# A change to a kernel

A Trainium2 kernel in Tile. Each change is traced through the code before it is run; then its result is given, and at the end why.

## The inputs

From the reference program:

~~~python
kernel_name = 'mk_prb_d2_jaxref_r8_4bf721'
~~~

The reference program's inputs, by name, type and shape:

~~~text
L0_attn_x: float32 [2, 1024, 512]
L0_attn_Wqkv: float32 [512, 384]
L0_attn_bqkv: float32 [384]
L0_attn_Wo: float32 [128, 512]
L0_attn_bo: float32 [512]
L0_ffn_W_res: float32 [16, 512]
L0_ffn_W_pre: float32 [4, 512]
L0_ffn_W_post: float32 [4, 512]
L0_ffn_H_res_base: float32 [4, 4]
L0_ffn_H_pre_base: float32 [4]
L0_ffn_H_post_base: float32 [4]
L0_ffn_gate: float32 [1]
L0_ffn_W_branch: float32 [128, 128]
L1_attn_Wq: float32 [4096, 512]
L1_attn_Wk_down: float32 [256, 512]
L1_attn_Wv_down: float32 [256, 512]
L1_attn_Wk_up: float32 [1024, 256]
L1_attn_Wv_up: float32 [1024, 256]
L1_attn_Wo: float32 [512, 4096]
L1_ffn_weight: float32 [512, 512]
L1_ffn_lora_A: float32 [8, 512, 16]
L1_ffn_lora_B: float32 [8, 16, 512]
L1_ffn_gw1: float32 [32, 512]
L1_ffn_gb1: float32 [32]
L1_ffn_ln_gamma: float32 [32]
L1_ffn_ln_beta: float32 [32]
L1_ffn_gw2: float32 [8, 32]
L1_ffn_gb2: float32 [8]
~~~

## The kernel

This version passes the check below. Parts that the changes do not touch are left out, as marked.

~~~python
import itertools
import math
from contextlib import ExitStack
import concourse.bass as bass
import concourse.tile as tile
from concourse import mybir
from concourse._compat import with_exitstack
F16 = mybir.dt.float16
F32 = mybir.dt.float32
AF = mybir.ActivationFunctionType
ALU = mybir.AluOpType
AX = mybir.AxisListType
PSUM = bass.MemoryType.PSUM
P = 128
S = 1024
NB = 2
NT = S // P
H = 512
NC = H // P
NH = 32
NG = 8
NEG = -1e+30
CAPACITY = 768.0
LN_EPS = 1e-5
RMS_EPS = 1.1920929e-07
FB, HB, PB, LB, XB, WB = 4, 3, 3, 3, 4, 5
QR = 32
NR = P // QR
LG = ((0, 1, 2, 3), (4, 5, 6, 7))
MP = (1, 3, 6, 7)
NP = (1, 3, 5, 7)
LP = ((0, 1, 2, 4, 5, 6, 7), (0,))
F0 = (((0, 1, 2, 3), (4, 5, 6, 7)), (range(0, 8),))
FP = ((0, 2, 0, 2, 0, 2, 0, 2), (1, 1, 1, 1, 1, 1, 1, 1))
X1 = 4
SH = 4
SK0, SKN, MX0, MXN, LN1 = 1, 116, 122, 74, 198
G0, G1, GL, WT, LX, LA = 16, 200, 3, 220, 231, 240
AVD, WOD = 5, 10
KVN, QN, QNN, QH = 19, 18, 24, 1
FW, FF = 212, 221
BS, BP, BV = 4, 3, 1
CQ, CV = (0, 1), (1, 0)
PSCALE = 16384.0
@with_exitstack
def tile_model(ctx: ExitStack, tc: tile.TileContext, out: bass.AP, a: dict):
    nc = tc.nc
    V, A, G = nc.vector, nc.scalar, nc.gpsimd
    const = ctx.enter_context(tc.tile_pool(name="const", bufs=1))
    sb = ctx.enter_context(tc.tile_pool(name="sb", bufs=2))
    ps = ctx.enter_context(tc.tile_pool(name="ps", bufs=2, space=PSUM))
    count = [0]
    def T(tag, shape, dt=F32, bufs=None):
        count[0] += 1
        kw = {} if bufs is None else {"bufs": bufs}
        return sb.tile(shape, dt, tag=tag, name=f"{tag}_{count[0]}", **kw)
    def C(name, shape, dt=F32):
        return const.tile(shape, dt, tag=name, name=name)
    def PP(shape=(P, 512)):
        count[0] += 1
        return ps.tile(list(shape), F32, tag="pp", name=f"pp_{count[0]}", bufs=BP)
    def bc(ap, axis, n):
        return ap.unsqueeze(axis).to_broadcast(
            [*ap.shape[:axis], n, *ap.shape[axis:]])
    PASSES = ((0, 0), (0, 1), (1, 0))
    def mm3(dst, pairs):
        n = len(pairs)
        for i, (lhs, rhs) in enumerate(pairs):
            for j, (l, r) in enumerate(PASSES):
                nc.tensor.matmul(dst, lhs(l), rhs(r),
                                 start=(i == 0 and j == 0),
                                 stop=(i == n - 1 and j == 2))
    def split_pool(stage, hl_hi, hl_lo, scale):
        G.tensor_scalar(stage, stage, scale, 1.0, ALU.mult, ALU.mult)
        G.tensor_scalar(hl_hi, stage, 1.0, 1.0, ALU.mult, ALU.mult)
        G.tensor_tensor(hl_lo, stage, hl_hi, ALU.subtract)
    def split_dve(src, hl_hi, hl_lo, scale):
        V.tensor_scalar(hl_hi, src, scale, None, ALU.mult)
        V.scalar_tensor_tensor(hl_lo, src, scale, hl_hi, ALU.mult, ALU.subtract)
    def evac(src, hl_hi, hl_lo, scale):
        A.activation(hl_hi, src, AF.Copy, scale=scale)
        return V.scalar_tensor_tensor(hl_lo, src, scale, hl_hi, ALU.mult, ALU.subtract)
# ... lines 83 to 93 left out
    acc = {}
    def load_x(b):
        for t in range(NT):
            acc[b, t] = C(f"acc{b}_{t}", [P, H])
            nc.sync.dma_start(acc[b, t], a["x"][(b * NT + t) * P:(b * NT + t + 1) * P, :])
# ... lines 99 to 101 left out
    def part0(*shape):
        n = math.prod(shape)
        v = w0[:, cut[0]:cut[0] + n]
        cut[0] += n
        return v
# ... lines 107 to 128 left out
    gs = C("gs", [P, 2])
    def split_w0a():
        evac(st_v[:, :, 128:152], wv0[:, :, 0, 128:152], wv0[:, :, 1, 128:152], 256.0)
        evac(st_v[:, :, 0:128], wv0[:, :, 0, 0:128], wv0[:, :, 1, 0:128], 8.0)
    def split_w0b():
        evac(st_qk, wqk0[:, :, 0, :], wqk0[:, :, 1, :], 8.0)
        A.activation(bqkv, bqkv, AF.Copy, scale=32.0)
        split_pool(st_o[:, 0:P], wb0[:, 0], wb0[:, 1], 32.0)
        split_pool(st_o[:, P:], wo0[:, 0], wo0[:, 1], 32.0)
        split_pool(bo_st, bo[:, 0], bo[:, 1], 32.0)
        A.activation(gs[:, 1:2], gate, AF.Exp, scale=-1.0)
        V.tensor_scalar(gs[:, 0:1], gs[:, 1:2], 1.0, 4.0, ALU.add, ALU.mult)
        V.reciprocal(gs[:, 0:1], gs[:, 0:1])
        V.tensor_tensor(gs[:, 1:2], gs[:, 1:2], gs[:, 0:1], ALU.mult)
    last_pool, last_row, last_T = [None], [None], [None]
    last_hi, last_lo, last_hm = [None], [None], [None]
    def after(*insts):
        st = ExitStack()
        for i in insts:
            st.enter_context(tc.issue_after(i.ins))
        return st
    def rsqrt(y, ve, tag):
        t = T(tag, list(ve.shape), bufs=2)
        A.activation(t, ve, AF.Ln)
        A.activation(y, t, AF.Exp, scale=-0.5)
        V.tensor_tensor(t, y, y, ALU.mult)
        V.tensor_tensor(t, t, ve, ALU.mult)
        V.tensor_scalar(t, t, -0.5, 1.5, ALU.mult, ALU.add)
        V.tensor_tensor(y, y, t, ALU.mult)
    def layernorm(b, tag):
        mv = C(f"mv{tag}{b}", [P, NT, 2])
        rs = C(f"rs{tag}{b}", [P, 3, NT])
        return mv, rs
    def layernorm_tiles(b, mv, rs, ts):
        ve = T("ve", [P, NT], bufs=2)
        sl = slice(ts[0], ts[-1] + 1)
        for t in ts:
            st = T("bnst", [P, 6], bufs=2)
            V.bn_stats(st, acc[b, t])
            V.bn_aggr(mv[:, t, :], st)
        V.tensor_scalar(ve[:, sl], mv[:, sl, 1], LN_EPS, None, ALU.add)
        rsqrt(rs[:, 0, sl], ve[:, sl], "rs")
        V.tensor_scalar(rs[:, 2, sl], rs[:, 0, sl], 4.0, None, ALU.mult)
        V.scalar_tensor_tensor(rs[:, 1, sl], mv[:, sl, 0], -1.0, rs[:, 2, sl],
                               ALU.mult, ALU.mult)
    def normed_T(b, mv, rs, t, dst, pool, tags=(("f2k", FB), ("h2k", HB))):
        xn = T(tags[0][0], [P, NC, P], bufs=tags[0][1])
        xf = xn.rearrange("p c d -> p (c d)")
        hl = T(tags[1][0], [P, NC, 2, P], F16, bufs=tags[1][1])
        if pool == 2:
            A.activation(xf, acc[b, t], AF.Identity, scale=rs[:, 2, t:t + 1], bias=rs[:, 1, t:t + 1])
        elif pool:
            G.tensor_scalar(xf, acc[b, t], rs[:, 2, t:t + 1], rs[:, 1, t:t + 1], ALU.mult, ALU.add)
        else:
            V.tensor_scalar(xf, acc[b, t], rs[:, 2, t:t + 1], rs[:, 1, t:t + 1], ALU.mult, ALU.add)
        last_hi[0] = A.activation(hl[:, :, 0, :], xn, AF.Copy)
        eng = G if pool else V
        lo = eng.tensor_tensor(hl[:, :, 1, :], xn, hl[:, :, 0, :], ALU.subtract)
        (last_pool if pool else last_lo)[0] = lo
        last_T[0] = nc.sync.dma_start_transpose(dst, hl.rearrange("p c l d -> p (c l d)"))
    def proj_T(w, xT, half):
        p = PP()
        sl = slice(4 * half, 4 * half + 4)
        mm3(p, [(lambda l, c=c: w(c, l), lambda r, c=c: xT[:, sl, 2 * c + r, :])
                for c in range(NC)])
        return p
    def rows_scores(q, K, W):
        pieces = [(0, W)] if W <= 512 else [(0, W // 2), (W // 2, W // 2)]
        got = []
        for o, w in pieces:
            count[0] += 1
            pt = ps.tile([P, 512], F32, tag="s", name=f"s_{count[0]}", bufs=BS)
            mm3(pt[:, :w], [(q, lambda r: K[:, r, o:o + w])])
            got.append((o, w, pt))
        return got
    def rows_exp(pieces, causal, scale):
        W = pieces[-1][0] + pieces[-1][1]
        Pm = T("P", [P, S], bufs=PB)
        nm = T("nm", [P, 2], bufs=4)
        last = None
        for k, (o, w, pt) in enumerate(pieces):
            first = 1.0e30 if last is None else last
            if causal and o + w == W:
                last_row[0] = V.tensor_tensor_reduce(Pm[:, o:o + w], pt[:, :w], mask[:, 512 - w:],
                                       -scale, first, ALU.add, ALU.min,
                                       nm[:, k:k + 1])
            else:
                last_row[0] = V.tensor_scalar(Pm[:, o:o + w], pt[:, :w], -scale, first,
                                ALU.mult, ALU.min, accum_out=nm[:, k:k + 1])
            last = nm[:, k:k + 1]
# ... lines 219 to 222 left out
    def rows_pad(W):
        n = -(-W // P)
        hl = T("Phl", [P, 2 * S], F16, bufs=LB)[:, :2 * n * P].rearrange("p (l k) -> p l k", l=2)
        if W < n * P:
            G.memset(hl[:, :, W:], 0.0)
        return hl
    def rows_hi(Pm, r, W, pool, hl):
        V.reciprocal(r[:, 1:2], r[:, 0:1])
        A.activation(r[:, 1:2], r[:, 1:2], AF.Copy, scale=PSCALE)
        if pool:
            A.activation(Pm[:, :W], Pm[:, :W], AF.Copy, scale=r[:, 1:2])
            A.activation(hl[:, 0, :W], Pm[:, :W], AF.Copy)
        else:
            A.activation(hl[:, 0, :W], Pm[:, :W], AF.Copy, scale=r[:, 1:2])
    def rows_lo(Pm, r, W, pool, hl, dst):
        if pool:
            G.tensor_tensor(hl[:, 1, :W], Pm[:, :W], hl[:, 0, :W], ALU.subtract)
        else:
            V.scalar_tensor_tensor(hl[:, 1, :W], Pm[:, :W], r[:, 1:2], hl[:, 0, :W],
                                   ALU.mult, ALU.subtract)
        nc.sync.dma_start_transpose(dst, hl.rearrange("p l k -> p (l k)"))
    pending = []
    def row_step(q=None, K=None, W=None, causal=None, scale=None, dst=None, pool=None):
        if q is not None:
            pieces = rows_scores(q, K, W)
        old = None
        if pending:
            old = pending.pop()
            rows_hi(*old[:5])
        if q is not None:
            pending.append((*rows_exp(pieces, causal, scale), pool, rows_pad(W), dst))
        if old:
            rows_lo(*old)
    def out_tile():
        count[0] += 1
        return ps.tile([P, 512], F32, tag="av", name=f"av_{count[0]}", bufs=BV)
    def attn_out(p, Vh, PT, nj):
        for j in range(nj):
            for k, (l, r) in enumerate(PASSES):
                nc.tensor.matmul(p, Vh(j, l), PT(r * nj + j),
                                 start=(j == 0 and k == 0),
                                 stop=(j == nj - 1 and k == 2))
    SC0 = 1.0 / (math.sqrt(128.0) * 1024.0)
    logit, Hm, sk = {}, {}, {}
    def front0(b):
        mv, rs = layernorm(b, "a")
        xT = T("xT", [P, NT, 2 * NC, P], F16, bufs=1)
        for ts in F0[b]:
            layernorm_tiles(b, mv, rs, ts)
            for t in ts:
                if b == 0:
                    tags = ("wq", 4), (("h2k", HB), ("wo", WB))[t % 2]
                    normed_T(b, mv, rs, t, xT[:, t], FP[b][t], tags)
                    if t == X1:
                        with tc.issue_after(last_T[0].ins):
                            load_x(1)
                else:
                    normed_T(b, mv, rs, t, xT[:, t], FP[b][t])
            if b == 0 and ts[0] == 0:
                split_w0a()
        lead = [x[0] for x in (last_pool, last_hi, last_lo)]
        ms = T("rms", [P, NT], bufs=2)
        V.tensor_tensor(ms, rs[:, 0], rs[:, 0], ALU.mult)
        V.tensor_tensor(ms, ms, mv[:, :, 1], ALU.mult)
        V.tensor_scalar(ms, ms, RMS_EPS, None, ALU.add)
        rf = T("rf", [P, NT], bufs=2)
        rsqrt(rf, ms, "rs")
        V.tensor_scalar(rf, rf, 1.0 / 1024.0, None, ALU.mult)
        lg = C(f"lg{b}", [P, NT, 24])
        Vh = T("V", [P, NT, 2, P], F16, bufs=2)
        for t in range(NT):
            p = PP()
            mm3(p[:, :152], [(lambda l, c=c: xT[:, t, 2 * c + l, :],
                              lambda r, c=c: wv0[:, c, r, :]) for c in range(NC)])
            V.scalar_tensor_tensor(lg[:, t, :], p[:, 128:152], rf[:, t:t + 1], base24,
                                   ALU.mult, ALU.add)
            if CV[b]:
                vf = T("y", [P, P], bufs=1)
                A.activation(vf, p[:, 0:128], AF.Copy)
                A.activation(Vh[:, t, 0, :], vf, AF.Copy)
                G.tensor_tensor(Vh[:, t, 1, :], vf, Vh[:, t, 0, :], ALU.subtract)
            else:
                evac(p[:, 0:128], Vh[:, t, 0, :], Vh[:, t, 1, :], 1.0)
        logit[b] = lg
        hh = C(f"hh{b}", [P, NT, 2, 4])
        l4 = lg[:, :, 16:24].rearrange("p t (k n) -> p t k n", k=2)
        mx = T("hmx", [P, NT, 2], bufs=1)
        V.tensor_reduce(mx, l4, AX.X, ALU.max)
        V.tensor_tensor(hh, l4, bc(mx, 3, 4), ALU.subtract)
        A.activation(hh, hh, AF.Exp)
        V.tensor_reduce(mx, hh, AX.X, ALU.add)
        V.reciprocal(mx, mx)
        V.tensor_tensor(hh, hh, bc(mx, 3, 4), ALU.mult)
        V.tensor_scalar(hh[:, :, 1, :], hh[:, :, 1, :], 1.0 / 128.0, None, ALU.mult)
        if b == 0:
            with after(*lead):
                split_w0b()
        Q = T("Q", [P, 2, S], F16, bufs=2)
        K = T("K", [P, 2, S], F16, bufs=2)
        for half in range(2):
            sl = slice(512 * half, 512 * half + 512)
            for k, dst in ((0, Q), (1, K)):
                p = proj_T(lambda c, l: wqk0[:, c, l, k * P:(k + 1) * P], xT, half)
                if CQ[b]:
                    qf = T("f2k", [P, 512], bufs=FB)
                    A.activation(qf, p, AF.Identity, bias=bqkv[:, k:k + 1])
                    A.activation(dst[:, 0, sl], qf, AF.Copy)
                    G.tensor_tensor(dst[:, 1, sl], qf, dst[:, 0, sl], ALU.subtract)
                    continue
                A.activation(dst[:, 0, sl], p, AF.Identity, bias=bqkv[:, k:k + 1])
                V.scalar_tensor_tensor(dst[:, 1, sl], p, bqkv[:, k:k + 1],
                                       dst[:, 0, sl], ALU.add, ALU.subtract)
        return Q, K, Vh, xT, hh, rs
    def branch0(b, xT, hh):
        y4s = []
        for t in range(NT):
            p = PP((P, 4, P))
            for n in range(4):
                mm3(p[:, n], [(lambda l: xT[:, t, 2 * n + l, :], lambda r: wb0[:, r, :])])
            y4 = T("wq", [P, 4, P], bufs=4)
            for n in range(4):
                A.activation(y4[:, n], p[:, n], AF.Copy, scale=hh[:, t, 0, n:n + 1])
            G.tensor_tensor(y4[:, 0:2], y4[:, 0:2], y4[:, 2:4], ALU.add)
            y = T("ysum", [P, P], bufs=8)
            G.tensor_tensor(y, y4[:, 0], y4[:, 1], ALU.add)
            y4s.append(y)
        return y4s
    def branch0_add(b, t, y4, hh):
        y = y4
        y4 = T("f2k", [P, 4, P], bufs=FB)
        G.tensor_tensor(y4, bc(y, 1, 4), bc(hh[:, t, 1, :], 2, P), ALU.mult)
        af = acc[b, t]
        G.tensor_tensor(af, af, y4.rearrange("p i c -> p (i c)"), ALU.add)
    def attn0_rows(b, half, Q, K):
        PTs = []
        for i in range(4 * half, 4 * half + 4):
            if i % 2 == 0:
                PTs.append(T("PT", [P, 2 * NT, 2, P], F16, bufs=3))
            row_step(lambda l: Q[:, l, i * P:(i + 1) * P], K, S, False, SC0, PTs[-1][:, :, i % 2],
                     i in LP[b])
        row_step()
        return PTs
    def attn0_out(b, half, Vh, PTs):
        p = out_tile()
        for k in range(2):
            attn_out(p[:, 256 * k:256 * k + 256], lambda j, l: Vh[:, j, l, :],
                     lambda n: PTs[k][:, n].rearrange("p a b -> p (a b)"), NT)
        ao = T("f2k", [P, 512], bufs=FB)
        bv = bqkv[:, 2:3]
        A.activation(ao, p, AF.Identity, bias=bv, scale=1.0 / PSCALE)
        hl = T("wo", [P, 2, 512], F16, bufs=WB)
        A.activation(hl[:, 0], ao, AF.Copy)
        G.tensor_tensor(hl[:, 1], ao, hl[:, 0], ALU.subtract)
        for q in range(4):
            t = 4 * half + q
            p = PP()
            for r in range(2):
                nc.tensor.matmul(p, row, bo[:, r], start=(r == 0), stop=False)
            for k, (l, r) in enumerate(PASSES):
                nc.tensor.matmul(p, hl[:, l, q * P:(q + 1) * P], wo0[:, r, :],
                                 start=False, stop=(k == 2))
            V.scalar_tensor_tensor(acc[b, t], p, 1.0 / 1024.0, acc[b, t], ALU.mult, ALU.add)
    def sinkhorn(b, lg, lo=0, hi=NT):
        ts = slice(lo, hi)
        if (b, 0) not in sk:
            for k, n in enumerate((16, 16, 16, 4, 4, 8)):
                sk[b, k] = T(f"sk{k}", [P, NT, n], bufs=1)
            Hm[b] = C(f"Hm{b}", [P, NT, 4, 4])
        Z, Kt, M = [sk[b, k][:, ts].rearrange("p t (i j) -> p t i j", j=4) for k in range(3)]
        aa, bb = sk[b, 3][:, ts], sk[b, 4][:, ts]
        h2 = sk[b, 5][:, ts].rearrange("p t (i j) -> p t i j", j=2)
        Hb = Hm[b][:, ts]
        f2 = lambda x: x.rearrange("p t i j -> p (t i) j")
        f1 = lambda x: x.rearrange("p t i -> p (t i)")
        cols = lambda x: x.rearrange("p t i j -> p t j i")
        def over_i(x):
            return bc(x, 2, 4)
        def over_j(x):
            return bc(f1(x), 2, 4)
        V.tensor_scalar(Z.rearrange("p t i j -> p t (i j)"), lg[:, ts, 0:16], 10.0, None, ALU.mult)
        yield
        V.tensor_reduce(aa, Z, AX.X, ALU.max)
        V.tensor_tensor(f2(Z), f2(Z), over_j(aa), ALU.subtract)
        A.activation(M, Z, AF.Exp)
        V.tensor_reduce(aa, M, AX.X, ALU.add)
        A.activation(aa, aa, AF.Ln)
        V.tensor_tensor(f2(Z), f2(Z), over_j(aa), ALU.subtract)
        V.tensor_reduce(bb, cols(Z), AX.X, ALU.max)
        V.tensor_tensor(Z, Z, over_i(bb), ALU.subtract)
        A.activation(M, Z, AF.Exp)
        V.tensor_reduce(bb, cols(M), AX.X, ALU.add)
        A.activation(bb, bb, AF.Ln)
        V.tensor_tensor(Z, Z, over_i(bb), ALU.subtract)
        A.activation(Kt, Z, AF.Exp)
        yield
        def sums(d, x, rows):
            if b == 0:
                V.tensor_reduce(d, x if rows else cols(x), AX.X, ALU.add)
            elif rows:
                G.tensor_tensor(h2, x[:, :, :, 0:2], x[:, :, :, 2:4], ALU.add)
                G.tensor_tensor(d, h2[:, :, :, 0], h2[:, :, :, 1], ALU.add)
            else:
                h3 = h2.rearrange("p t i j -> p t (i j)").rearrange("p t (k j) -> p t k j", k=2)
                G.tensor_tensor(h3, x[:, :, 0:2, :], x[:, :, 2:4, :], ALU.add)
                G.tensor_tensor(d, h3[:, :, 0, :], h3[:, :, 1, :], ALU.add)
            V.reciprocal(d, d)
        E = V if b == 0 else G
        x = Kt
        for it in range(1, 50):
            if x is not Kt:
                E.tensor_tensor(M, Kt, over_i(bb), ALU.mult)
            sums(aa, x, True)
            x = M
            if b == 0:
                yield
            E.tensor_tensor(f2(M), f2(Kt), over_j(aa), ALU.mult)
            sums(bb, M, False)
            if it == 25:
                A.activation(aa, aa, AF.Ln)
                A.activation(bb, bb, AF.Ln)
                V.tensor_tensor(f2(Z), f2(Z), over_j(aa), ALU.add)
                V.tensor_tensor(Z, Z, over_i(bb), ALU.add)
                A.activation(Kt, Z, AF.Exp)
                x = Kt
            yield
        V.tensor_tensor(M, M, over_i(bb), ALU.mult)
        V.tensor_scalar(Hb, M, gs[:, 0:1], None, ALU.mult)
        for n in range(4):
            last_hm[0] = V.tensor_scalar(Hb[:, :, n, n], Hb[:, :, n, n], gs[:, 1:2], None, ALU.add)
    def mix0_units(b, t, rs, pool):
        got = {}
        def load():
            xr = got["xr"] = T("xr", [P, H], bufs=XB)
            with after(t0):
                nc.sync.dma_start(xr, a["x"][(b * NT + t) * P:(b * NT + t + 1) * P, :])
            with tc.issue_after(p0.ins):
                G.tensor_scalar(xr, xr, rs[:, 2, t:t + 1], rs[:, 1, t:t + 1], ALU.mult, ALU.add)
        def stream(j):
            xj = got["xr"][:, j * P:(j + 1) * P]
            if pool:
                m = T("f2k", [P, H], bufs=FB)
                for i in range(NC):
                    A.activation(m[:, i * P:(i + 1) * P], xj, AF.Copy, scale=Hm[b][:, t, i, j:j + 1])
                G.tensor_tensor(acc[b, t], acc[b, t], m, ALU.add)
                return
            for i in range(NC):
                d = acc[b, t][:, i * P:(i + 1) * P]
                V.scalar_tensor_tensor(d, xj, Hm[b][:, t, i, j:j + 1], d, ALU.mult, ALU.add)
        return [load] + [lambda j=j: stream(j) for j in range(NC)]
    def mix0(b, t, rs, pool):
        for f in mix0_units(b, t, rs, pool):
            f()
    SC1 = 1.0 / (math.sqrt(128.0) * 128.0)
    xT1, cmp, last_lat = {}, {}, [None]
    def lat_weights():
        wl = T("PT", [P, 4, 2, NC, P], F16, bufs=3)
        for mc in range(4):
            st = T("f2k", [P, NC, P], bufs=FB)
            nc.gpsimd.dma_start(st, a["Wlat"][mc])
            split_pool(st, wl[:, mc, 0], wl[:, mc, 1], 32.0)
        return wl
    def lat_block(b, wl, th):
        return proj_T(lambda c, l: wl[:, l, c, :], xT1[b], th)
    def lat_evac(b, mc, th, p):
        cm = cmp[b]
        for hh in range(2):
            h = 2 * mc + hh
            for par in range(2):
                src = p[hh * 64:hh * 64 + 64, :].rearrange("p (m a e) -> p e a m", a=4, e=2)[:, par]
                dst = cm[par * 64:par * 64 + 64, :, :, h * P + 64 * th:h * P + 64 * th + 64]
                last_lat[0] = evac(src, dst[:, :, 0, :], dst[:, :, 1, :], 0.125)
    def latents(b, wl=None):
        cmp[b] = T("cmp", [P, NC, 2, S], F16, bufs=1)
        if wl is not None:
            for th in range(2):
                for mc in range(4):
                    lat_evac(b, mc, th, lat_block(b, wl[:, mc], th))
    def lat_w(mc):
        st = T("f2k", [P, NC, P], bufs=FB)
        nc.gpsimd.dma_start(st, a["Wlat"][mc])
        w1 = T("h2k", [P, 2, NC, P], F16, bufs=HB)
        split_pool(st, w1[:, 0], w1[:, 1], 32.0)
        return w1
    def load_w(tag, src, scale, bufs):
        st = T("f2k", [P, 512], bufs=FB)
        nc.gpsimd.dma_start(st, src)
        hl = T(tag, [P, 2, 512], F16, bufs=bufs)
        split_pool(st, hl[:, 0], hl[:, 1], scale)
        return hl
    def kv(b, g):
        got = {}
        def load():
            w = load_w(*(("wo",) if g + b == 0 else ("h2k",)), a["Wup"][g], 32.0, HB if g + b else WB)
            got["w"] = w.rearrange("p l (s c d) -> p l s c d", s=2, c=2)
            got["K"] = T("K", [P, 2, S], F16, bufs=2)
            got["V"] = T("V", [P, 2, NT, P], F16, bufs=2)
        def keys(half):
            w, K, cm = got["w"], got["K"], cmp[b]
            sl = slice(512 * half, 512 * half + 512)
            p = PP()
            mm3(p, [(lambda l, c=c: w[:, l, 0, c, :],
                     lambda r, c=c: cm[:, c, r, sl]) for c in range(2)])
            evac(p, K[:, 0, sl], K[:, 1, sl], 1.0 / 64.0)
        def values(half):
            w, Vh, cm = got["w"], got["V"], cmp[b]
            p = PP((P, 4, P))
            for q in range(4):
                t = 4 * half + q
                mm3(p[:, q], [(lambda l, c=c: cm[:, 2 + c, l, t * P:(t + 1) * P],
                               lambda r, c=c: w[:, r, 1, c, :]) for c in range(2)])
            sl = slice(4 * half, 4 * half + 4)
            evac(p, Vh[:, 0, sl], Vh[:, 1, sl], 1.0 / 64.0)
        fs = [load] + [lambda f=f, h=h: f(h) for f in (keys, values) for h in range(2)]
        return got, fs
    def qproj(b, w, Q, hh, half):
        p = proj_T(lambda c, l: w[:, l, c, :], xT1[b], half)
        evac(p.rearrange("p (b q) -> p b q", q=QR), Q[:, 0, :, hh, :], Q[:, 1, :, hh, :], 0.125)
    def wo_block(b, t, ao, wos, last):
        p = PP()
        mm3(p, [(lambda l, h=h: ao[:, l, h, :],
                 lambda r, h=h: wos[h][:, r, :]) for h in range(4)])
        V.scalar_tensor_tensor(acc[b, t], p, 1.0 / 256.0, acc[b, t], ALU.mult, ALU.add)
        if last:
            nc.scalar.dma_start(out[(b * NT + t) * P:(b * NT + t + 1) * P, :], acc[b, t])
    def group_av(Vh, PT, c, k, p):
        attn_out(p.rearrange("p (h b q) -> p b h q", h=4, q=QR)[:, 2 * k:2 * k + 2].rearrange(
                     "p b h q -> p h b q"), lambda j, l: Vh[:, l, j, :],
                 lambda n: PT[:, n].rearrange("p b (h q) -> p h b q", q=QR), c + 1)
        if k == 0:
            return None
        ao = T("ao", [P, 2, 4, P], F16, bufs=2)
        hi, lo = [ao[:, l].rearrange("p h q -> p (h q)") for l in range(2)]
        evac(p, hi, lo, 1.0 / PSCALE)
        return ao
    qw = {}
    def load_q(g, hh):
        n = 4 * (g % NG) + hh
        qw[g, hh] = load_w("wq", a["Wq"][n], 32.0, 4).rearrange("p l (c d) -> p l c d", c=NC)
    def layer1_attn(kv0, start, extra):
        N, NS = NB * NG, S // QR
        fill = {}
        def at(g, s, f):
            g, s = g + s // NS, s % NS
            fill.setdefault((g, s), []).append(f)
        kvs, Qs, PTs, avs, aos, wos = [{} for _ in range(6)]
        def q_unit(g, u):
            half, hh = divmod(u, 4)
            if hh == 0:
                Qs[g, half] = T("Q", [P, 2, NS // 2, 4, QR], F16, bufs=2)
            qproj(g // NG, qw[g, hh], Qs[g, half], hh, half)
        def load_wo(g, hh):
            n = 4 * (g % NG) + hh
            wos[g, hh] = load_w("wo", a["WoT"][n * P:(n + 1) * P, :], 32.0, WB)
        def av(g, c, k):
            if k == 0:
                avs[g, c] = out_tile()
            aos[g, c] = group_av(kvs[g]["V"], PTs[g, 2 * c + k], c, k, avs[g, c])
        def wo(g, c):
            wo_block(g // NG, c, aos[g, c], [wos[g, h] for h in range(4)], g % NG == NG - 1)
        kvs[0], fs = kv0
        for f in fs[1:]:
            f()
        for u in range(4):
            q_unit(0, u)
        start()
        for hh in range(4):
            load_wo(0, hh)
        for g in range(N):
            if g + 1 < N:
                new = (g + 1) % NG == 0
                kvs[g + 1], fs = kv((g + 1) // NG, (g + 1) % NG)
                for k, f in enumerate(fs):
                    at(g, KVN + 2 * k if new else 1 + 4 * k, f)
                for hh in range(4):
                    at(g, 6 + 4 * hh, lambda g=g, hh=hh: load_q(g + 1, hh))
                for u in range(4):
                    at(g, QNN + 2 * u if new else QN + 4 * u, lambda g=g, u=u: q_unit(g + 1, u))
                for hh in range(4):
                    at(g, 34 + 2 * hh, lambda g=g, hh=hh: load_wo(g + 1, hh))
            for u in range(4):
                at(g, QH + (1 if (g + 1) % NG == 0 else 3) * u, lambda g=g, u=u: q_unit(g, 4 + u))
            for c in range(NT):
                for k in range(2):
                    at(g, 4 * c + 2 * k + AVD, lambda g=g, c=c, k=k: av(g, c, k))
                at(g, 4 * c + WOD, lambda g=g, c=c: wo(g, c))
        for k, fs in extra.items():
# ... lines 609 to 624 left out
    def gating_w():
        st = T("f2k", [P, NC, 32], bufs=FB)
        nc.gpsimd.dma_start(st, a["gw1T"])
        hl = C("gw1", [P, NC, 2, 32], F16)
        split_dve(st, hl[:, :, 0, :], hl[:, :, 1, :], 32.0)
        return hl
    def gating_h(h, t, gw1, xt):
        p = PP()[:, :32]
        mm3(p, [(lambda l, c=c: xt[:, 2 * c + l, :],
                 lambda r, c=c: gw1[:, c, r, :]) for c in range(NC)])
        V.scalar_tensor_tensor(h[:, t], p, 1.0 / 128.0, gb1, ALU.mult, ALU.add)
# ... lines 636 to 638 left out
        rs = T("grs", [P, NT], bufs=1)
# ... lines 640 to 698 left out
    def ffn_w():
        w = T("cmp", [P, 6, 2, H], F16, bufs=1)
        parts = [(a["WmT"][c * P:(c + 1) * P, :], 64.0) for c in range(NC)]
        parts += [(a["loraA"], 4.0), (a["loraB"], 16.0)]
        for k, (src, scale) in enumerate(parts):
            st = T("f2k", [P, H], bufs=FB)
            nc.gpsimd.dma_start(st, src)
            split_pool(st, w[:, k, 0], w[:, k, 1], scale)
            ffw["ABCDEF"[k]] = w[:, k]
    def ffn_block(b, t):
        xT = xT1[b]
        pa = PP()
        la = ffw["E"].rearrange("p l (c d) -> p l c d", c=NC)
        mm3(pa[:, :P], [(lambda l, c=c: xT[:, t, 2 * c + l, :],
                         lambda r, c=c: la[:, r, c, :]) for c in range(NC)])
        tw = T("tw", [P, 8, 16], bufs=1)
        V.scalar_tensor_tensor(tw, pa[:, :P].rearrange("p (e r) -> p e r", r=16), 1.0 / 16.0,
                               bc(wts[b][:, t, :], 2, 16), ALU.mult, ALU.mult)
        hl = T("twhl", [P, 2, P], F16, bufs=1)
        split_dve(tw.rearrange("p e r -> p (e r)"), hl[:, 0], hl[:, 1], 1.0)
        tT = T("twT", [P, 2, P], F16, bufs=1)
        nc.sync.dma_start_transpose(tT, hl.rearrange("p l d -> p (l d)"))
        p = PP()
        mm3(p, [(lambda l, c=c: xT[:, t, 2 * c + l, :],
                 lambda r, c=c: ffw["ABCD"[c]][:, r, :]) for c in range(NC)]
            + [(lambda l: tT[:, l, :], lambda r: ffw["F"][:, r, :])])
        V.scalar_tensor_tensor(acc[b, t], p, 1.0 / 256.0, acc[b, t], ALU.mult, ALU.add)
    f0, ln1 = {}, {}
    f0[0] = front0(0)
    p0, t0 = last_pool[0], last_T[0]
    for _ in itertools.zip_longest(*[sinkhorn(0, logit[0], lo, lo + SH)
                                     for lo in range(0, NT, SH)]):
        pass
    hm0 = last_hm[0]
    with tc.issue_after(last_pool[0].ins):
        wl = lat_weights()
    y4s = branch0(0, *f0[0][3:5])
    for t in range(NT):
        branch0_add(0, t, y4s[t], f0[0][4])
    for half in range(2):
        attn0_out(0, half, f0[0][2], attn0_rows(0, half, *f0[0][:2]))
    f0[1] = front0(1)
    y4s = branch0(1, *f0[1][3:5])
    def attn0_1():
        for half in range(2):
            with after(hm0):
                PT = attn0_rows(1, half, *f0[1][:2])
            attn0_out(1, half, f0[1][2], PT)
    def new_xT(b):
        xT1[b] = T("xT", [P, NT, 2 * NC, P], F16, bufs=1)
    def xT_tile(b, t, pool):
        normed_T(b, *ln1[b], t, xT1[b][:, t], pool)
    def tile_of(b, t):
        d = T("h2k", [P, 2 * NC, P], F16, bufs=HB)
        normed_T(b, *ln1[b], t, d, True, (("f2k", FB), ("xr", XB)))
        return d
    for hh in range(4):
        load_q(0, hh)
    kv0 = kv(0, 0)
    kv0[1][0]()
    new_xT(0)
    ln1[0] = layernorm(0, "b")
    for k, ts in enumerate(LG):
        for t in ts:
            mix0(0, t, f0[0][5], t in MP)
        layernorm_tiles(0, *ln1[0], ts)
        for t in ts:
            xT_tile(0, t, t in NP)
    latents(0, wl)
    gw1 = gating_w()
    chain = sinkhorn(1, logit[1])
    with tc.issue_after(last_lat[0].ins):
        next(chain)
    def late_norm():
        ln1[1] = layernorm(1, "b")
        layernorm_tiles(1, *ln1[1], range(NT))
    extra = {}
    def put(h, s, f):
        s += NT * h
        extra.setdefault((s // (S // QR), s % (S // QR)), []).append(f)
    def chain_step():
        with tc.issue_after(last_row[0].ins):
            next(chain, None)
    for k in range(51):
        put(0, SK0 + k * SKN // 51, chain_step)
    for t in range(NT):
        for k, f in enumerate(mix0_units(1, t, f0[1][5], True)):
            put(0, MX0 + MXN * (4 * t + max(k - 1, 0)) // 32, f)
    for t in range(NT):
        put(1, 2 * t, lambda t=t: branch0_add(1, t, y4s[t], f0[1][4]))
    hs, gates, dts, lw = {}, {}, {}, {}
    def gate_start(b):
        hs[b] = T("xr", [P, NT, 32], bufs=XB)
        gates[b] = gating(b, hs[b])
    def gate_step(b):
        next(gates[b], None)
    for b, s in ((0, G0), (1, G1)):
        put(0, s, lambda b=b: gate_start(b))
        for t in range(NT):
            if b == 0:
                put(0, s + t, lambda t=t: gating_h(hs[0], t, gw1, xT1[0][:, t]))
            else:
                put(0, s + t, lambda t=t: dts.update({t: tile_of(1, t)}))
                put(0, s + t + GL, lambda t=t: gating_h(hs[1], t, gw1, dts[t]))
        for k in range(10):
            put(0, s + NT + GL + k, lambda b=b: gate_step(b))
    put(0, LN1, late_norm)
    put(0, WT, weights_of)
    put(0, LX, lambda: new_xT(1))
    for t in range(NT):
        put(0, LX + t, lambda t=t: xT_tile(1, t, t % 2 == 1))
    def lat_unit(mc, th):
        if mc + th == 0:
            latents(1)
        lat_evac(1, mc, th, lat_block(1, lw[mc], th))
    for mc in range(4):
        put(0, LA + 2 * mc - 4, lambda mc=mc: lw.update({mc: lat_w(mc)}))
        for th in range(2):
            put(0, LA + 2 * mc + th, lambda mc=mc, th=th: lat_unit(mc, th))
    put(0, FW, ffn_w)
    put(58, 2, ffn_w)
    for t in range(NT):
        put(0, FF + t, lambda t=t: ffn_block(0, t))
        put(60, 2 * t, lambda t=t: ffn_block(1, t))
    layer1_attn(kv0, attn0_1, extra)
def kernel(**inputs):
    import numpy as np
    import concourse.bacc as bacc
    from concourse.bass_utils import run_bass_kernel_spmd
    g = {k: np.asarray(v) for k, v in inputs.items()}
    c = np.ascontiguousarray
    kd = g["L1_attn_Wk_down"].reshape(NG, 32, H)
    vd = g["L1_attn_Wv_down"].reshape(NG, 32, H)
    lat = np.concatenate([kd, vd], axis=1).reshape(4, P, NC, P)
    res = np.concatenate([g["L0_ffn_W_res"], g["L0_ffn_W_pre"], g["L0_ffn_W_post"]]).T
    up = np.stack([g["L1_attn_Wk_up"].reshape(NG, P, 2, P),
                   g["L1_attn_Wv_up"].reshape(NG, P, 2, P)])
    arrays = {
        "x": g["L0_attn_x"].reshape(NB * S, H),
        "Wvr": np.concatenate([g["L0_attn_Wqkv"][:, 256:384], res], axis=1)
        .reshape(NC, P, 152).transpose(1, 0, 2).reshape(P, -1),
        "Wqk": g["L0_attn_Wqkv"][:, 0:256].reshape(NC, P, 256).transpose(1, 0, 2).reshape(P, -1),
        "bqkv": g["L0_attn_bqkv"].reshape(3, P).T,
        "Wbo": np.concatenate([g["L0_ffn_W_branch"], g["L0_attn_Wo"]], axis=1),
        "bo": g["L0_attn_bo"],
        "consts": np.concatenate([g[n].reshape(-1) for n in (
            "L0_ffn_H_res_base", "L0_ffn_H_pre_base", "L0_ffn_H_post_base", "L0_ffn_gate",
            "L1_ffn_gb1", "L1_ffn_ln_gamma", "L1_ffn_ln_beta", "L1_ffn_gb2", "L1_ffn_gw2")]),
        "Wq": g["L1_attn_Wq"].reshape(NH, P, NC, P).transpose(0, 3, 2, 1).reshape(NH, P, H),
        "Wlat": lat.transpose(0, 3, 2, 1),
        "Wup": up.transpose(1, 4, 0, 3, 2).reshape(NG, P, H),
        "WoT": g["L1_attn_Wo"].T,
        "WmT": g["L1_ffn_weight"].T,
        "loraA": g["L1_ffn_lora_A"].transpose(1, 0, 2).reshape(NC, P, P).transpose(1, 0, 2).reshape(P, H),
        "loraB": g["L1_ffn_lora_B"].reshape(P, H),
        "gw1T": g["L1_ffn_gw1"].reshape(32, NC, P).transpose(2, 1, 0),
    }
    nc = bacc.Bacc("TRN2", target_bir_lowering=False, num_devices=1)
    feed, aps = {}, {}
    for name, v in arrays.items():
        feed[f"in_{name}"] = c(v)
        aps[name] = nc.dram_tensor(f"in_{name}", feed[f"in_{name}"].shape, F32,
                                   kind="ExternalInput").ap()
    out = nc.dram_tensor("out_0", (NB * S, H), F32, kind="ExternalOutput").ap()
    with tile.TileContext(nc, schedule_with_timeline_sim=True) as tc:
        tile_model(tc, out, aps)
    r = run_bass_kernel_spmd(nc, [feed], core_ids=[0])
    return r.results[0]["out_0"].reshape(NB, S, H)
~~~

## The check

Each version is built for the chip and then run in the instruction-level simulator with its race detector on. The run must end, and the outputs must be finite and agree with the reference within bounds. A version can fail by a data race, a semaphore race, a deadlock, NaN or inf, wrong values, a read of memory that it has not written, or a refusal by the build. The simulator fills memory that was never written with NaN and refuses most reads of bytes that still belong to an earlier tile. Tile gives a tile its slot at its first write; tiles of one tag take their slots in the order in which the code first writes them, while other ready work may be reordered; a deadlock over slots is found when the kernel is built.

## Change 1, to the kernel above

~~~diff
--- before.py
+++ after.py
@@ -28,19 +28,19 @@
 NR = P // QR
 LG = ((0, 1, 2, 3), (4, 5, 6, 7))
 MP = (1, 3, 6, 7)
-NP = (1, 3, 5, 7)
+NP = (2, 2, 2, 2, 0, 2, 0, 2)
 LP = ((0, 1, 2, 4, 5, 6, 7), (0,))
 F0 = (((0, 1, 2, 3), (4, 5, 6, 7)), (range(0, 8),))
-FP = ((0, 2, 0, 2, 0, 2, 0, 2), (1, 1, 1, 1, 1, 1, 1, 1))
-X1 = 4
-SH = 4
+FP = ((0, 2, 0, 2, 0, 2, 0, 2), (2, 2, 2, 2, 2, 2, 2, 2))
+X1 = 7
+CA, CB, CC = 5, 1, 2
 SK0, SKN, MX0, MXN, LN1 = 1, 116, 122, 74, 198
 G0, G1, GL, WT, LX, LA = 16, 200, 3, 220, 231, 240
 AVD, WOD = 5, 10
 KVN, QN, QNN, QH = 19, 18, 24, 1
 FW, FF = 212, 221
 BS, BP, BV = 4, 3, 1
-CQ, CV = (0, 1), (1, 0)
+CQ, CV = (0, 1), (0, 0)
 PSCALE = 16384.0
 @with_exitstack
 def tile_model(ctx: ExitStack, tc: tile.TileContext, out: bass.AP, a: dict):
@@ -192,12 +192,14 @@
         mm3(p, [(lambda l, c=c: w(c, l), lambda r, c=c: xT[:, sl, 2 * c + r, :])
                 for c in range(NC)])
         return p
+    def srow():
+        count[0] += 1
+        return ps.tile([P, 512], F32, tag="s", name=f"s_{count[0]}", bufs=BS)
     def rows_scores(q, K, W):
         pieces = [(0, W)] if W <= 512 else [(0, W // 2), (W // 2, W // 2)]
         got = []
         for o, w in pieces:
-            count[0] += 1
-            pt = ps.tile([P, 512], F32, tag="s", name=f"s_{count[0]}", bufs=BS)
+            pt = srow()
             mm3(pt[:, :w], [(q, lambda r: K[:, r, o:o + w])])
             got.append((o, w, pt))
         return got
@@ -264,7 +266,7 @@
                                  stop=(j == nj - 1 and k == 2))
     SC0 = 1.0 / (math.sqrt(128.0) * 1024.0)
     logit, Hm, sk = {}, {}, {}
-    def front0(b):
+    def front0(b, between=lambda: None):
         mv, rs = layernorm(b, "a")
         xT = T("xT", [P, NT, 2 * NC, P], F16, bufs=1)
         for ts in F0[b]:
@@ -278,6 +280,7 @@
                             load_x(1)
                 else:
                     normed_T(b, mv, rs, t, xT[:, t], FP[b][t])
+                    between()
             if b == 0 and ts[0] == 0:
                 split_w0a()
         lead = [x[0] for x in (last_pool, last_hi, last_lo)]
@@ -291,7 +294,7 @@
         lg = C(f"lg{b}", [P, NT, 24])
         Vh = T("V", [P, NT, 2, P], F16, bufs=2)
         for t in range(NT):
-            p = PP()
+            p = PP() if t % 2 or b else srow()
             mm3(p[:, :152], [(lambda l, c=c: xT[:, t, 2 * c + l, :],
                               lambda r, c=c: wv0[:, c, r, :]) for c in range(NC)])
             V.scalar_tensor_tensor(lg[:, t, :], p[:, 128:152], rf[:, t:t + 1], base24,
@@ -303,6 +306,7 @@
                 G.tensor_tensor(Vh[:, t, 1, :], vf, Vh[:, t, 0, :], ALU.subtract)
             else:
                 evac(p[:, 0:128], Vh[:, t, 0, :], Vh[:, t, 1, :], 1.0)
+            between()
         logit[b] = lg
         hh = C(f"hh{b}", [P, NT, 2, 4])
         l4 = lg[:, :, 16:24].rearrange("p t (k n) -> p t k n", k=2)
@@ -333,7 +337,7 @@
                 V.scalar_tensor_tensor(dst[:, 1, sl], p, bqkv[:, k:k + 1],
                                        dst[:, 0, sl], ALU.add, ALU.subtract)
         return Q, K, Vh, xT, hh, rs
-    def branch0(b, xT, hh):
+    def branch0(b, xT, hh, between):
         y4s = []
         for t in range(NT):
             p = PP((P, 4, P))
@@ -343,9 +347,12 @@
             for n in range(4):
                 A.activation(y4[:, n], p[:, n], AF.Copy, scale=hh[:, t, 0, n:n + 1])
             G.tensor_tensor(y4[:, 0:2], y4[:, 0:2], y4[:, 2:4], ALU.add)
-            y = T("ysum", [P, P], bufs=8)
+            if b == 0 and t % 4 == 0:
+                ya = T("ao", [P, 4, P], bufs=2)
+            y = T("ysum", [P, P], bufs=8) if b else ya[:, t % 4]
             G.tensor_tensor(y, y4[:, 0], y4[:, 1], ALU.add)
             y4s.append(y)
+            between()
         return y4s
     def branch0_add(b, t, y4, hh):
         y = y4
@@ -353,13 +360,14 @@
         G.tensor_tensor(y4, bc(y, 1, 4), bc(hh[:, t, 1, :], 2, P), ALU.mult)
         af = acc[b, t]
         G.tensor_tensor(af, af, y4.rearrange("p i c -> p (i c)"), ALU.add)
-    def attn0_rows(b, half, Q, K):
+    def attn0_rows(b, half, Q, K, between=lambda: None):
         PTs = []
         for i in range(4 * half, 4 * half + 4):
             if i % 2 == 0:
                 PTs.append(T("PT", [P, 2 * NT, 2, P], F16, bufs=3))
             row_step(lambda l: Q[:, l, i * P:(i + 1) * P], K, S, False, SC0, PTs[-1][:, :, i % 2],
                      i in LP[b])
+            between()
         row_step()
         return PTs
     def attn0_out(b, half, Vh, PTs):
@@ -382,16 +390,13 @@
                 nc.tensor.matmul(p, hl[:, l, q * P:(q + 1) * P], wo0[:, r, :],
                                  start=False, stop=(k == 2))
             V.scalar_tensor_tensor(acc[b, t], p, 1.0 / 1024.0, acc[b, t], ALU.mult, ALU.add)
-    def sinkhorn(b, lg, lo=0, hi=NT):
-        ts = slice(lo, hi)
-        if (b, 0) not in sk:
-            for k, n in enumerate((16, 16, 16, 4, 4, 8)):
+    def sinkhorn(b, lg):
+        for k, n in enumerate((16, 16, 16, 4, 4, 8)):
+            if b == 1 or k not in (1, 5):
                 sk[b, k] = T(f"sk{k}", [P, NT, n], bufs=1)
-            Hm[b] = C(f"Hm{b}", [P, NT, 4, 4])
-        Z, Kt, M = [sk[b, k][:, ts].rearrange("p t (i j) -> p t i j", j=4) for k in range(3)]
-        aa, bb = sk[b, 3][:, ts], sk[b, 4][:, ts]
-        h2 = sk[b, 5][:, ts].rearrange("p t (i j) -> p t i j", j=2)
-        Hb = Hm[b][:, ts]
+        Hb = Hm[b] = C(f"Hm{b}", [P, NT, 4, 4])
+        Z, M = [sk[b, k].rearrange("p t (i j) -> p t i j", j=4) for k in (0, 2)]
+        aa, bb = sk[b, 3], sk[b, 4]
         f2 = lambda x: x.rearrange("p t i j -> p (t i) j")
         f1 = lambda x: x.rearrange("p t i -> p (t i)")
         cols = lambda x: x.rearrange("p t i j -> p t j i")
@@ -399,7 +404,7 @@
             return bc(x, 2, 4)
         def over_j(x):
             return bc(f1(x), 2, 4)
-        V.tensor_scalar(Z.rearrange("p t i j -> p t (i j)"), lg[:, ts, 0:16], 10.0, None, ALU.mult)
+        V.tensor_scalar(Z.rearrange("p t i j -> p t (i j)"), lg[:, :, 0:16], 10.0, None, ALU.mult)
         yield
         V.tensor_reduce(aa, Z, AX.X, ALU.max)
         V.tensor_tensor(f2(Z), f2(Z), over_j(aa), ALU.subtract)
@@ -413,30 +418,55 @@
         V.tensor_reduce(bb, cols(M), AX.X, ALU.add)
         A.activation(bb, bb, AF.Ln)
         V.tensor_tensor(Z, Z, over_i(bb), ALU.subtract)
+        chain = chain_dve if b == 0 else chain_pool
+        yield from chain(b, Z, M, aa, bb, over_i, over_j, f2)
+        V.tensor_scalar(Hb, M, gs[:, 0:1], None, ALU.mult)
+        for n in range(4):
+            last_hm[0] = V.tensor_scalar(Hb[:, :, n, n], Hb[:, :, n, n], gs[:, 1:2], None, ALU.add)
+    def chain_pool(b, Z, M, aa, bb, over_i, over_j, f2):
+        Kt = sk[b, 1].rearrange("p t (i j) -> p t i j", j=4)
+        h2 = sk[b, 5].rearrange("p t (i j) -> p t i j", j=2)
+        h3 = h2.rearrange("p t i j -> p t (i j)").rearrange("p t (k j) -> p t k j", k=2)
         A.activation(Kt, Z, AF.Exp)
+        x = Kt
         yield
-        def sums(d, x, rows):
-            if b == 0:
-                V.tensor_reduce(d, x if rows else cols(x), AX.X, ALU.add)
-            elif rows:
-                G.tensor_tensor(h2, x[:, :, :, 0:2], x[:, :, :, 2:4], ALU.add)
-                G.tensor_tensor(d, h2[:, :, :, 0], h2[:, :, :, 1], ALU.add)
-            else:
-                h3 = h2.rearrange("p t i j -> p t (i j)").rearrange("p t (k j) -> p t k j", k=2)
-                G.tensor_tensor(h3, x[:, :, 0:2, :], x[:, :, 2:4, :], ALU.add)
-                G.tensor_tensor(d, h3[:, :, 0, :], h3[:, :, 1, :], ALU.add)
-            V.reciprocal(d, d)
-        E = V if b == 0 else G
-        x = Kt
         for it in range(1, 50):
             if x is not Kt:
-                E.tensor_tensor(M, Kt, over_i(bb), ALU.mult)
-            sums(aa, x, True)
+                G.tensor_tensor(M, Kt, over_i(bb), ALU.mult)
+            G.tensor_tensor(h2, x[:, :, :, 0:2], x[:, :, :, 2:4], ALU.add)
+            G.tensor_tensor(aa, h2[:, :, :, 0], h2[:, :, :, 1], ALU.add)
             x = M
-            if b == 0:
-                yield
-            E.tensor_tensor(f2(M), f2(Kt), over_j(aa), ALU.mult)
-            sums(bb, M, False)
+            yield
+            V.reciprocal(aa, aa)
+            G.tensor_tensor(f2(M), f2(Kt), over_j(aa), ALU.mult)
+            G.tensor_tensor(h3, x[:, :, 0:2, :], x[:, :, 2:4, :], ALU.add)
+            G.tensor_tensor(bb, h3[:, :, 0, :], h3[:, :, 1, :], ALU.add)
+            yield
+            V.reciprocal(bb, bb)
+            if it == 25:
+                A.activation(aa, aa, AF.Ln)
+                A.activation(bb, bb, AF.Ln)
+                V.tensor_tensor(f2(Z), f2(Z), over_j(aa), ALU.add)
+                V.tensor_tensor(Z, Z, over_i(bb), ALU.add)
+                A.activation(Kt, Z, AF.Exp)
+                x = Kt
+        V.tensor_tensor(M, M, over_i(bb), ALU.mult)
+    def chain_dve(b, Z, M, aa, bb, over_i, over_j, f2):
+        cols = M.rearrange("p t i j -> p t j i")
+        Kt = srow()[:, :NT * 16].rearrange("p (t i j) -> p t i j", i=4, j=4)
+        A.activation(Kt, Z, AF.Exp)
+        x = Kt
+        yield
+        for it in range(1, 50):
+            if x is not Kt:
+                V.tensor_tensor(M, Kt, over_i(bb), ALU.mult)
+            V.tensor_reduce(aa, x, AX.X, ALU.add)
+            V.reciprocal(aa, aa)
+            x = M
+            yield
+            V.tensor_tensor(f2(M), f2(Kt), over_j(aa), ALU.mult)
+            V.tensor_reduce(bb, cols, AX.X, ALU.add)
+            V.reciprocal(bb, bb)
             if it == 25:
                 A.activation(aa, aa, AF.Ln)
                 A.activation(bb, bb, AF.Ln)
@@ -446,32 +476,35 @@
                 x = Kt
             yield
         V.tensor_tensor(M, M, over_i(bb), ALU.mult)
-        V.tensor_scalar(Hb, M, gs[:, 0:1], None, ALU.mult)
-        for n in range(4):
-            last_hm[0] = V.tensor_scalar(Hb[:, :, n, n], Hb[:, :, n, n], gs[:, 1:2], None, ALU.add)
-    def mix0_units(b, t, rs, pool):
+    def mix0_units(b, t, rs, pool, y=None, hh=None):
         got = {}
         def load():
             xr = got["xr"] = T("xr", [P, H], bufs=XB)
             with after(t0):
                 nc.sync.dma_start(xr, a["x"][(b * NT + t) * P:(b * NT + t + 1) * P, :])
+            if b == 0:
+                A.activation(xr, xr, AF.Identity, scale=rs[:, 2, t:t + 1], bias=rs[:, 1, t:t + 1])
+                return
             with tc.issue_after(p0.ins):
                 G.tensor_scalar(xr, xr, rs[:, 2, t:t + 1], rs[:, 1, t:t + 1], ALU.mult, ALU.add)
+        n = NC if y is None else NC + 1
         def stream(j):
-            xj = got["xr"][:, j * P:(j + 1) * P]
+            xj = y if j == NC else got["xr"][:, j * P:(j + 1) * P]
+            by = [hh[:, t, 1, i:i + 1] if j == NC else Hm[b][:, t, i, j:j + 1] for i in range(NC)]
             if pool:
                 m = T("f2k", [P, H], bufs=FB)
                 for i in range(NC):
-                    A.activation(m[:, i * P:(i + 1) * P], xj, AF.Copy, scale=Hm[b][:, t, i, j:j + 1])
+                    A.activation(m[:, i * P:(i + 1) * P], xj, AF.Copy, scale=by[i])
                 G.tensor_tensor(acc[b, t], acc[b, t], m, ALU.add)
                 return
+            if j == 0:
+                got["d"] = PP()
             for i in range(NC):
-                d = acc[b, t][:, i * P:(i + 1) * P]
-                V.scalar_tensor_tensor(d, xj, Hm[b][:, t, i, j:j + 1], d, ALU.mult, ALU.add)
-        return [load] + [lambda j=j: stream(j) for j in range(NC)]
-    def mix0(b, t, rs, pool):
-        for f in mix0_units(b, t, rs, pool):
-            f()
+                sl = slice(i * P, (i + 1) * P)
+                src = acc[b, t] if j == 0 else got["d"]
+                dst = acc[b, t] if j == n - 1 else got["d"]
+                V.scalar_tensor_tensor(dst[:, sl], xj, by[i], src[:, sl], ALU.mult, ALU.add)
+        return [load] + [lambda j=j: stream(j) for j in range(n)]
     SC1 = 1.0 / (math.sqrt(128.0) * 128.0)
     xT1, cmp, last_lat = {}, {}, [None]
     def lat_weights():
@@ -491,12 +524,8 @@
                 src = p[hh * 64:hh * 64 + 64, :].rearrange("p (m a e) -> p e a m", a=4, e=2)[:, par]
                 dst = cm[par * 64:par * 64 + 64, :, :, h * P + 64 * th:h * P + 64 * th + 64]
                 last_lat[0] = evac(src, dst[:, :, 0, :], dst[:, :, 1, :], 0.125)
-    def latents(b, wl=None):
+    def latents(b):
         cmp[b] = T("cmp", [P, NC, 2, S], F16, bufs=1)
-        if wl is not None:
-            for th in range(2):
-                for mc in range(4):
-                    lat_evac(b, mc, th, lat_block(b, wl[:, mc], th))
     def lat_w(mc):
         st = T("f2k", [P, NC, P], bufs=FB)
         nc.gpsimd.dma_start(st, a["Wlat"][mc])
@@ -580,11 +609,7 @@
         def wo(g, c):
             wo_block(g // NG, c, aos[g, c], [wos[g, h] for h in range(4)], g % NG == NG - 1)
         kvs[0], fs = kv0
-        for f in fs[1:]:
-            f()
-        for u in range(4):
-            q_unit(0, u)
-        start()
+        start(fs[1:], lambda u: q_unit(0, u))
         for hh in range(4):
             load_wo(0, hh)
         for g in range(N):
@@ -726,19 +751,21 @@
     f0, ln1 = {}, {}
     f0[0] = front0(0)
     p0, t0 = last_pool[0], last_T[0]
-    for _ in itertools.zip_longest(*[sinkhorn(0, logit[0], lo, lo + SH)
-                                     for lo in range(0, NT, SH)]):
-        pass
+    wl = lat_weights()
+    chain0 = sinkhorn(0, logit[0])
+    def adv(n):
+        for _ in range(n):
+            next(chain0, None)
+    adv(3)
+    PTs = attn0_rows(0, 0, *f0[0][:2], lambda: adv(CA))
+    ys0 = branch0(0, *f0[0][3:5], lambda: adv(CB))
+    attn0_out(0, 0, f0[0][2], PTs)
+    PTs = attn0_rows(0, 1, *f0[0][:2], lambda: adv(CA))
+    attn0_out(0, 1, f0[0][2], PTs)
+    f0[1] = front0(1, lambda: adv(CC))
+    y4s = branch0(1, *f0[1][3:5], lambda: adv(CB))
+    adv(200)
     hm0 = last_hm[0]
-    with tc.issue_after(last_pool[0].ins):
-        wl = lat_weights()
-    y4s = branch0(0, *f0[0][3:5])
-    for t in range(NT):
-        branch0_add(0, t, y4s[t], f0[0][4])
-    for half in range(2):
-        attn0_out(0, half, f0[0][2], attn0_rows(0, half, *f0[0][:2]))
-    f0[1] = front0(1)
-    y4s = branch0(1, *f0[1][3:5])
     def attn0_1():
         for half in range(2):
             with after(hm0):
@@ -759,16 +786,26 @@
     new_xT(0)
     ln1[0] = layernorm(0, "b")
     for k, ts in enumerate(LG):
-        for t in ts:
-            mix0(0, t, f0[0][5], t in MP)
+        units = [mix0_units(0, t, f0[0][5], t in MP, ys0[t], f0[0][4]) for t in ts]
+        for fs in itertools.zip_longest(*units):
+            for f in fs:
+                f()
         layernorm_tiles(0, *ln1[0], ts)
         for t in ts:
-            xT_tile(0, t, t in NP)
-    latents(0, wl)
+            xT_tile(0, t, NP[t])
+    def start(kvf, q):
+        latents(0)
+        for mc in range(4):
+            lat_evac(0, mc, 0, lat_block(0, wl[:, mc], 0))
+        for u in range(4):
+            q(u)
+        for mc in range(4):
+            lat_evac(0, mc, 1, lat_block(0, wl[:, mc], 1))
+        for f in kvf:
+            f()
+        attn0_1()
     gw1 = gating_w()
     chain = sinkhorn(1, logit[1])
-    with tc.issue_after(last_lat[0].ins):
-        next(chain)
     def late_norm():
         ln1[1] = layernorm(1, "b")
         layernorm_tiles(1, *ln1[1], range(NT))
@@ -779,8 +816,8 @@
     def chain_step():
         with tc.issue_after(last_row[0].ins):
             next(chain, None)
-    for k in range(51):
-        put(0, SK0 + k * SKN // 51, chain_step)
+    for k in range(102):
+        put(0, SK0 + k * SKN // 102, chain_step)
     for t in range(NT):
         for k, f in enumerate(mix0_units(1, t, f0[1][5], True)):
             put(0, MX0 + MXN * (4 * t + max(k - 1, 0)) // 32, f)
@@ -820,7 +857,7 @@
     for t in range(NT):
         put(0, FF + t, lambda t=t: ffn_block(0, t))
         put(60, 2 * t, lambda t=t: ffn_block(1, t))
-    layer1_attn(kv0, attn0_1, extra)
+    layer1_attn(kv0, start, extra)
 def kernel(**inputs):
     import numpy as np
     import concourse.bacc as bacc
~~~

### Trace

**Step 1. The hunks.**
1. Constants: `NP` becomes a table indexed by tile, `FP[1]` all 2, `X1` 7, `SH` replaced by `CA, CB, CC = 5, 1, 2`, `CV` (0, 0).
2. `srow()` names a PSUM tile of tag "s" (`bufs=BS`, 4).
3. `front0` gains `between`; for b = 0, even t takes `srow()` in place of `PP()`.
4. `branch0` gains `between`; for b = 0, y lives in a quarter of `ya`, tag "ao".
5. `attn0_rows` gains `between`.
6. `sinkhorn` loses `lo`/`hi`; for b = 0 tags sk1 and sk5 are skipped. The loop splits into `chain_pool` (Kt in SBUF) and `chain_dve` (Kt in PSUM).
7. `mix0_units`: ScalarE normalises for b = 0; a fifth stream adds the branch; the running sum sits in a `PP` tile.
8. `latents` loses its loop; `layer1_attn` calls `start(fs[1:], ...)`.
9. The top level interleaves chain 0 with batch 0 and the start of batch 1; `start` is redefined; the b = 1 chain takes 102 steps.

**Step 2. Does chain 0 advance fully before `Hm[0]` is read?** There is one yield after the Z scale, one after the `Kt` exp, and two per trip for 49 trips: 100 in all. `adv(3)` covers Z, Kt and the first half trip. Then come 4·5 = 20 rows, 8 branch tiles, 20 rows, (8 + 8)·2 = 32 in `front0(1)`, and 8 more, making 91. `adv(200)` runs the rest, including the `Hb` writes and `last_hm`. Only then is `hm0 = last_hm[0]` taken and `mix0_units(0, ...)` streamed. Closed.

**Step 3. Is the iteration in `chain_dve` the same arithmetic?** On trip 1, x is Kt, so aa is the row sum of Kt, inverted; M = Kt·aa; bb is the column sum of M through `cols = M.rearrange(...)`. On trip 2, M = Kt·bb first. On trip 25, logs of aa and bb go into Z, Kt is rewritten and x = Kt, so trip 26 skips the bb product as the removed loop did. After trip 49, `M·bb` closes. M is written on trip 1 before any read of it.

**Step 4. Is Kt in PSUM legal?** It is 8·16 = 128 fp32 columns, 512 B of one bank. ScalarE writes it as fp32. VectorE reads it in `tensor_tensor(M, Kt, over_i(bb), ...)`, with M and bb in SBUF, so there is one PSUM input. The Trainium skill's PSUM page says a second PSUM tensor input reads as zeros; none occurs. No G instruction names this Kt: `chain_pool` uses `sk[b, 1]`, an SBUF tile.

**Step 5. Can the held slot starve tag "s"?** Kt takes one of four slots from `adv(3)` to the end of the chain. Each row takes two pieces of 512, so three slots remain: row 0 takes two, row 1 takes the third and waits for row 0's `rows_exp`, which needs no later piece. Slots come from a free pool, so a released one serves the next tile while Kt keeps its own. `front0(1)` uses only `PP()` because `if t % 2 or b` holds. The chain itself waits on no later "s" tile. Banks: 4 + 3 + 1 = 8. No cycle is found.

**Step 6. Does `mix0_units` add the same terms?** For t = 0 (not pool): j = 0 writes d = xj·Hm + acc for all four i, so all 512 columns of d are written before j = 1 reads them. For j = 1..3, d is updated; j = 4 has dst = acc, with `by` = `hh[:, t, 1, i]` and xj = y. This equals the removed `branch0_add`, whose product was y·hh[:, t, 1, :]. d is the only PSUM input of each instruction. For pool tiles, ScalarE builds m and G adds m to acc, all in SBUF. With b = 1, y is None, n = 4, and the separate `branch0_add(1, ...)` remains.

**Step 7. Slots in that loop.** Group 0 has non-pool t = 0, 2 and group 1 has 4, 5: two of three "pp" slots each, with no other `PP` call inside the streams. Four xr tiles meet `XB` = 4. Every unit has six functions, so `zip_longest` supplies no None.

**Step 8. `ya`.** [P, 4, P] fp32 is 2048 B; the later `ao` [P, 2, 4, P] fp16 is 2048 B too. Two tiles at t = 0 and 4 fill both slots; each quarter is written by the G add before its stream. Layer 1's first `ao` comes after the mix in code order, so the slots have been read out.

**Step 9. PT.** `wl` takes one of three (4·2·4·128·2 = 8192 B, as for the others). Each half of `attn0_rows` takes two, and `attn0_out(0, 0)` precedes the second half. In `start`, both passes over `wl` precede `attn0_1()`. The wait chain ends.

**Step 10. Is `start` in order?** `latents(0)` creates cmp; the four th = 0 blocks, `q(u)` with half 0, and the th = 1 blocks follow, then the keys and values that read cmp, then `attn0_1()`. All eight xT tiles are written by then. Layer 1's first Q tile takes the slot of batch 0's Q, whose rows are finished. `qw[0, hh]` is filled by `load_q(0, hh)` earlier.

**Step 11. Chain 1.** `sinkhorn(1, ...)` gives 100 yields, so the 101st call finishes. The 102 steps end at 1 + 101·116//102 = 115, before MX0 = 122, where `Hm[1]` is first read. h2 and h3 are views of one tile, written before each read, and each reciprocal precedes its use across the yield. The sk tags of batch 0 are finished by `adv(200)`.

**Step 12. Small points.** `p0` is set, since `FP[0]` contains 2. `X1` = 7 is reached in the second group, so `load_x(1)` runs before `front0(1)`. With pool == 2, `normed_T` has ScalarE form xf and G subtract from SBUF. `NP[t]` has eight entries. `CV` = 0 sends both batches to `evac`. The unseen parts of `gating`, `layer1_attn`, `rows_exp` and `weights_of` are left unjudged.

**Step 13. Weighing.** No fault follows from the printed lines. The riskiest new access is the long-lived Kt in tag "s"; its single PSUM operand per VectorE instruction, and three free slots against rows that drain themselves, close it. What doubt remains concerns scheduling around that held slot. The forecast is that the version passes.

Verdict before the run: it passes the check (chance of passing: 85 in 100).

### Result

The version passed the check. It also gave the right result on a Trainium2 chip.

## Why change 1 passed

A near version deadlocked:

~~~text
DeadlockException: Deadlock detected!
Tile xr_273_1990 (needed by I-1991, InstDMACopy from kernel.py::482) is waiting for a slot of tag 'xr' of pool 'sb' (bufs=4); all of that tag's slots are held by xr_243_1829, xr_244_1832, xr_245_1835, xr_246_1838.
Tile ysum_208_1588 (needed by I-1589, InstTensorTensor from kernel.py::351) is waiting for a slot of tag 'ysum' of pool 'sb' (bufs=8); all of that tag's slots are held by ysum_100_726, ysum_103_750, ysum_106_774, ysum_109_798, ysum_112_822, ysum_115_846, ysum_94_678, ysum_97_702.
[cut]
~~~

From that version to this one:

~~~diff
--- before.py
+++ after.py
@@ -348,5 +348,7 @@
                 A.activation(y4[:, n], p[:, n], AF.Copy, scale=hh[:, t, 0, n:n + 1])
             G.tensor_tensor(y4[:, 0:2], y4[:, 0:2], y4[:, 2:4], ALU.add)
-            y = T("ysum", [P, P], bufs=8)
+            if b == 0 and t % 4 == 0:
+                ya = T("ao", [P, 4, P], bufs=2)
+            y = T("ysum", [P, P], bufs=8) if b else ya[:, t % 4]
             G.tensor_tensor(y, y4[:, 0], y4[:, 1], ALU.add)
             y4s.append(y)
@@ -815,6 +817,6 @@
         with tc.issue_after(last_row[0].ins):
             next(chain, None)
-    for k in range(100):
-        put(0, SK0 + k * SKN // 100, chain_step)
+    for k in range(102):
+        put(0, SK0 + k * SKN // 102, chain_step)
     for t in range(NT):
         for k, f in enumerate(mix0_units(1, t, f0[1][5], True)):
~~~

The easiest place to break is the lifetime of batch 0's eight branch results. Change 1 keeps them in `ys0` until the fifth stream of `mix0_units`, which follows `branch0(1, ...)`. `branch0(1, ...)` writes eight more results, kept in `y4s`, which live on to `branch0_add(1, ...)`.

Sixteen results would need sixteen slots. The near version gave both batches `y = T("ysum", [P, P], bufs=8)`. Its message shows `ysum_208_1588`, needed by an `InstTensorTensor`, waiting while eight earlier `ysum` tiles, `ysum_94_678` to `ysum_115_846`, hold every slot. The freeing stream comes later in the code.

How `xr_273_1990` joins is likely this: batch 1's stalled G adds keep `wq` and then `pp` tiles busy, so the units for t = 0 and 2 cannot take their `got["d"] = PP()`. `load_q(0, hh)` also needs `wq` and keeps the `f2k` tiles that the pool units for t = 1 and 3 need, so all four `xr` tiles stay held. The message is cut, so that chain is not printed.

Here `ya[:, t % 4]` of tag "ao" carries batch 0: two tiles of four quarters make eight results, leaving `ysum` to batch 1. The first layer-1 `ao` follows the mix in the code.

The step count matters too: `sinkhorn(1, ...)` yields 100 times, so only a 101st `next` writes `Hm[1]`; 102 steps suffice. 100 would stop before it unless left-out lines advance the chain.

The deciding rule, tag slots at first write in code order, comes from the stated check; the message confirms the shortage.

The trace in hindsight. Step 8 came nearest to the deciding place: it finds that each `ya` tile is 2048 B, that two tiles fill both `ao` slots, and that the first layer-1 `ao` comes after the mix. It does not count `ysum`: sixteen live results would have met eight slots, and this version leaves batch 1 eight. Step 11's count holds: 100 yields, the 101st call finishes, and the last step falls at 1 + 101·116//102 = 115, before 122. Step 13's doubt about scheduling around the held `Kt` slot is settled for this build by the pass, and the separate chip run gave the right result. The left-out parts stayed unjudged, as step 12 says.

To carry over. When a change moves the last reader of a tag's tiles past the point where another batch first writes that tag, count the live tiles of both batches against `bufs`. When a generator gains yields, check that the calls exceed the yields by at least one.
